# A change to a kernel

A Trainium2 kernel in Tile for eight cores. Each change is traced through the code before it is run; then its result is given, and at the end why.

## The inputs

From the reference program:

~~~python
kernel_name = 'mk_prb_d1_jaxref_r8_bf320b'
_drawn_inputs = setup_float32
def setup_float32(seed: int=0):
    np.random.seed(seed)
    _w = jnp.asarray
    def _L0_attn_setup():
        import jax, jax.numpy as jnp
        import numpy as np
        B, S, D, H = (2, 256, 256, 16)
        HD = D // H
        NEG = jnp.float32(-1000000000.0)
        key = jax.random.key(0)
        ks = jax.random.split(key, 6)
        slopes = np.array([2 ** (-8.0 * (i + 1) / H) for i in range(H)], dtype=np.float32)
        return {'hidden_states': jax.random.normal(ks[0], (B, S, D), jnp.float32), 'qkv_w': jax.random.normal(ks[1], (3 * D, D), jnp.float32) * (1.0 / np.sqrt(D)), 'qkv_b': jax.random.normal(ks[2], (3 * D,), jnp.float32) * 0.01, 'out_w': jax.random.normal(ks[3], (D, D), jnp.float32) * (1.0 / np.sqrt(D)), 'out_b': jax.random.normal(ks[4], (D,), jnp.float32) * 0.01, 'alibi_slopes': jnp.asarray(slopes)}
    _L0_attn_in = _L0_attn_setup()
    def _L0_ffn_setup():
        import jax, jax.numpy as jnp
        import numpy as np
        B, S, H = (1, 128, 256)
        F = 128
        E = 16
        K = 2
        NS = 1
        ROUTE_SCALE = 1.0
        key = jax.random.key(0)
        ks = jax.random.split(key, 8)
        def w(k, shape, fan_in):
            return jax.random.normal(k, shape, jnp.float32) * fan_in ** (-0.5)
        return {'hidden_states': jax.random.normal(ks[0], (B, S, H), jnp.float32), 'gate_w': w(ks[1], (H, E), H), 'expert_bias': jnp.zeros((E,), jnp.float32), 'shared_gate_w': w(ks[2], (H, F * NS), H), 'shared_up_w': w(ks[3], (H, F * NS), H), 'shared_down_w': w(ks[4], (F * NS, H), F * NS), 'experts_gate_up': w(ks[5], (E, H, 2 * F), H), 'experts_down': w(ks[6], (E, F, H), F)}
    _L0_ffn_in = _L0_ffn_setup()
    _d = {'L0_attn_hidden_states': _L0_attn_in['hidden_states'], 'L0_attn_qkv_w': _L0_attn_in['qkv_w'], 'L0_attn_qkv_b': _L0_attn_in['qkv_b'], 'L0_attn_out_w': _L0_attn_in['out_w'], 'L0_attn_out_b': _L0_attn_in['out_b'], 'L0_attn_alibi_slopes': _L0_attn_in['alibi_slopes'], 'L0_ffn_gate_w': _L0_ffn_in['gate_w'], 'L0_ffn_expert_bias': _L0_ffn_in['expert_bias'], 'L0_ffn_shared_gate_w': _L0_ffn_in['shared_gate_w'], 'L0_ffn_shared_up_w': _L0_ffn_in['shared_up_w'], 'L0_ffn_shared_down_w': _L0_ffn_in['shared_down_w'], 'L0_ffn_experts_gate_up': _L0_ffn_in['experts_gate_up'], 'L0_ffn_experts_down': _L0_ffn_in['experts_down']}
    _x0 = _d['L0_attn_hidden_states']
    _d['L0_attn_hidden_states'] = jax.random.normal(jax.random.fold_in(jax.random.key(0), 1), (2, 1024, 256), dtype=_x0.dtype)
    del _x0
    return _d
def setup_float32(seed=0):
    import zlib
    import numpy as np
    out = dict(_drawn_inputs(seed))
    spreads = {'L0_ffn_expert_bias': (0.0, 0.1)}
    factors = {'L0_attn_qkv_b': 5.958, 'L0_attn_out_b': 7.617}
    for name, (base, spread) in spreads.items():
        noise = np.random.default_rng([zlib.crc32(name.encode()), seed]).standard_normal(out[name].shape)
        drawn = base * np.exp(spread * noise) if base else spread * noise
        out[name] = jnp.asarray(drawn.astype(out[name].dtype))
    for name, factor in factors.items():
        out[name] = (out[name] * factor).astype(out[name].dtype)
    return out
def setup_inputs():
    return {k: jnp.asarray(v).astype(jnp.bfloat16) for k, v in setup_float32(0).items()}
~~~

## The kernel

This version passes the check below.

~~~python
import numpy as np
import ml_dtypes
import concourse.bass as bass
from concourse import mybir
from concourse.replica_groups import (
    CoreAddress,
    get_dma_mask_from_physical,
    logical_to_physical_core_id,
)
BF = mybir.dt.bfloat16
F32 = mybir.dt.float32
U32 = mybir.dt.uint32
ALU = mybir.AluOpType
ACTF = mybir.ActivationFunctionType
ENG = mybir.EngineType
S, D, NE, FF = 1024, 256, 16, 128
BOUND_A = 0.4
XNORM2 = 257.0 * 1.02
HEADROOM = 72.0
DEN_MIN = 7e-33
GROUP = [list(range(8))]
def input_shard_spec():
    return {"L0_attn_hidden_states": ("core_a", None, None)}
def _tables():
    ident = np.eye(128, dtype=np.float32)
    k, q = np.mgrid[0:128, 0:128]
    mask = np.where(k > q, -1e30, 0.0).astype(np.float32)
    sel = np.zeros((128, 17), np.float32)
    pos = np.zeros((3, S + 256), np.float32)
    t = np.arange(S)
    pos[0, 0:S], pos[1, 0:S], pos[2, 0:S] = (t // 128) * 128, t % 128, 1
    for g in range(4):
        sel[32 * g : 32 * g + 16, g] = 1
        sel[32 * g : 32 * g + 32, 4 + g] = 1
        sel[32 * g + 16 : 32 * g + 18, 8 + g] = 1
        sel[32 * g + 18 : 32 * g + 20, 12 + g] = 1
        sel[32 * g + 20, 16] = 1
        pos[2, S + 32 * g + 20] = 1
        for r in range(2):
            pos[r, S + 32 * g + 16 + r] = 1
            pos[r, S + 128 + 32 * g + 18 + r] = -1
    bf = ml_dtypes.bfloat16
    return np.concatenate([ident, mask, sel], axis=1).astype(bf), pos.astype(bf)
PRIO = ()
class _Buf:
    def __init__(self, pool, make):
        self.pool, self.make, self.users, self.slot, self.t = pool, make, [], None, None
class _Task:
    pass
class Sched:
    GAIN = 25
    TICK = 8192 / 2.4
    WANT = 3500
    COUNT = {"w": 2, "sc": 2, "av": 1}
    LAT = {"PE": 200, "ACT": 150, "DVE": 130, "POOL": 110, None: 0}
    def __init__(self):
        self.tasks = []
    def buf(self, pool, make):
        return _Buf(pool, make)
    def add(self, eng, dur, fn, deps, prio, at=0, acq=(), use=(), mode="f", after=(), cols=None):
        t = _Task()
        t.cols = cols
        t.alts = eng if isinstance(eng, dict) else {eng: dur}
        t.multi = isinstance(eng, dict)
        t.fn, t.deps, t.prio, t.at, t.acq, t.mode = fn, list(deps), prio, at, list(acq), mode
        t.after = list(after)
        t.start = t.end = t.eng = None
        t.idx = len(self.tasks)
        for b in list(acq) + list(use):
            b.users.append(t)
        self.tasks.append(t)
        return t
    def weigh(self, prio):
        if prio:
            assert len(prio) == len(self.tasks)
            for t, p in zip(self.tasks, prio):
                t.prio = p
    def run(self, free, warm):
        slots = {p: [None] * n for p, n in self.COUNT.items()}
        scores = sum(1 for t in self.tasks if t.mode == "r")
        free = dict(free)
        pemode = "f"
        todo = list(self.tasks)
        done = []
        def slot_time(pool, need):
            times = []
            for p in (pool,) + (("sc",) if pool == "w" and not scores else ()):
                for i, b in enumerate(slots[p]):
                    if b is None:
                        times.append((0, p, i))
                    elif all(u.end is not None for u in b.users):
                        times.append((max(u.end + self.LAT[u.eng] for u in b.users), p, i))
            times.sort(key=lambda x: x[0])
            return times[:need] if len(times) >= need else None
        while todo:
            cands = []
            for t in todo:
                if any(d.end is None for d in t.deps + t.after):
                    continue
                st = None
                base = t.at
                ok = True
                if t.acq:
                    st = slot_time(t.acq[0].pool, len(t.acq))
                    if st is None:
                        ok = False
                    else:
                        base = max(base, st[-1][0])
                if not ok:
                    continue
                best = None
                for e, d in t.alts.items():
                    r = base
                    for x in t.deps:
                        same = x.eng == e and e == "PE"
                        r = max(r, x.end + (0 if same else self.LAT[x.eng]))
                    s = max(r, free[e]) if e else r
                    if e == "PE" and t.mode != pemode:
                        d = d + 109
                    if best is None or s + d < best[0] + best[1]:
                        best = (s, d, e)
                cands.append((best, t, st))
            assert cands, [t.idx for t in todo]
            s0 = min(c[0][0] for c in cands)
            eng = next(c[0][2] for c in cands if c[0][0] == s0)
            pick = min((c for c in cands if c[0][2] == eng and c[0][0] <= s0 + (700 if eng else 0)), key=lambda c: (c[0][0] + self.GAIN * c[1].prio, c[1].idx))
            (s, d, e), t, st = pick
            t.start, t.end, t.eng = s, s + d, e
            if e:
                free[e] = s + d
            if e == "PE":
                pemode = t.mode
            if t.acq:
                scores -= t.mode == "r"
                for (_, p, i), b in zip(st, t.acq):
                    slots[p][i] = b
                    b.slot = (p, i)
            todo.remove(t)
            done.append(t)
        self.order = sorted((t for t in done if t.fn), key=lambda t: (t.start, t.idx))
        first_down = min((t.start for t in done if getattr(t, "down", False)), default=10**9)
        pe = [t for t in self.order if t.eng == "PE"]
        cols = {}
        for t in pe:
            k = int(t.end // self.TICK)
            cols[k] = cols.get(k, 0) + (t.cols if t.cols is not None else (t.end - t.start) * 1.95)
        fill = {}
        for u, t in zip(pe, pe[1:]):
            gap, early, k = t.start - u.end, t.start < first_down, int(t.start // self.TICK)
            if gap > 200:
                n = int((gap - 70) // 131)
                if not early:
                    n = min(n, max(0, -int((cols.get(k, 0) - self.WANT) // 256)))
                if n > 0:
                    fill[t.idx] = (n, early)
                    cols[k] = cols.get(k, 0) + 256 * n
        for t in self.order:
            if t.idx in fill:
                warm(fill[t.idx][0], 256, fill[t.idx][1])
            self.emit(t)
    def emit(self, t):
        for b in t.acq:
            b.t = b.make(*b.slot)
        t.fn(t.eng) if t.multi else t.fn()
def kernel(tc, ins, outs):
    nc = tc.nc
    full = {k: v[tuple(slice(None) for _ in v.shape)] for k, v in ins.items()}
    x = full["L0_attn_hidden_states"][0]
    out = outs[0]
    qkv_w, qkv_b = full["L0_attn_qkv_w"], full["L0_attn_qkv_b"]
    out_w, out_b = full["L0_attn_out_w"], full["L0_attn_out_b"]
    slopes = full["L0_attn_alibi_slopes"]
    gate_w, ebias = full["L0_ffn_gate_w"], full["L0_ffn_expert_bias"]
    sg_w, su_w, sd_w = (full["L0_ffn_shared_gate_w"], full["L0_ffn_shared_up_w"], full["L0_ffn_shared_down_w"])
    e_gu, e_dn = full["L0_ffn_experts_gate_up"], full["L0_ffn_experts_down"]
    np_const, np_pos = _tables()
    d_const = nc.inline_tensor(np_const, name="tbl_const")
    d_pos = nc.inline_tensor(np_pos, name="tbl_pos")
    d_comb = nc.dram_tensor("comb_bounce", [2, NE, 128], BF)
    with (
        tc.sbuf_pool(name="cst", bufs=1) as cst,
        tc.sbuf_pool(name="wk", bufs=4) as wk,
        tc.sbuf_pool(name="wb", bufs=17) as wb,
        tc.sbuf_pool(name="sm", bufs=8) as sm,
        tc.psum_pool(name="pss", bufs=1) as pss,
        tc.psum_pool(name="psw", bufs=1) as psw,
        tc.psum_pool(name="psa", bufs=1) as psa,
    ):
        def T(shape, dt, name):
            return cst.tile(shape, dt, name=name)
        pid_p = nc.gpsimd.partition_id()
        ip = pid_p % 4
        junk = T([128, 512], BF, "junk")
        xt = T([128, 8, D], BF, "xt")
        wn = T([64, 3, D], BF, "wn")
        const = T([128, 273], BF, "const")
        hl = T([3, S + 256], BF, "hl")
        colx = T([128, 2], F32, "colx")
        cold = T([128, 4], F32, "cold")
        R = T([4, 2, 4, 32], BF, "R")
        sla = T([128, 16], BF, "sla")
        vb = T([128, 64], BF, "vb")
        won = T([128, 2, D], BF, "won")
        gw = T([128, 2, NE], BF, "gw")
        eb = T([128, NE], BF, "eb")
        ob = T([128, D], BF, "ob")
        wgu = [T([128, 2, 2, D], BF, f"wgu{k}") for k in range(8)]
        wd = [T([128, 4, D], BF, f"wd{k}") for k in range(4)]
        wsh = T([128, 2, 2, FF], BF, "wsh")
        wsd = T([128, D], BF, "wsd")
        nc.vector.memset(junk[:], 0.0)
        nc.vector.memset(R[:], 0.0)
        xr = x.rearrange("(kb p) h -> p kb h", p=128)
        nc.sync.dma_start(out=xt[:, 0:2, :], in_=xr[:, 0:2, :])
        nc.scalar.dma_start(out=xt[:, 2:4, :], in_=xr[:, 2:4, :])
        nc.sync.dma_start(out=xt[:, 4:6, :], in_=xr[:, 4:6, :])
        nc.scalar.dma_start(out=xt[:, 6:8, :], in_=xr[:, 6:8, :])
        nc.gpsimd.dma_start(
            out=wn[:],
            in_=qkv_w.rearrange("(s r o) h -> r o s h", s=3, r=4)[bass.ds(ip, 1)].rearrange("u o s h -> (u o) s h"),
        )
        nc.gpsimd.dma_start(
            out=vb[:],
            in_=qkv_b[512:768].rearrange("(r n) -> r n", r=4)[bass.ds(ip, 1)].broadcast_to([128, 64]),
        )
        nc.scalar.dma_start(out=const[:], in_=d_const[:, :])
        nc.sync.dma_start(out=hl[:], in_=d_pos[:, :])
        for r in range(2):
            nc.sync.dma_start(out=R[:, r, :, 0:16], in_=qkv_b[256 * r : 256 * r + 256].rearrange("(hg g d) -> hg g d", g=4, d=16))
        nc.gpsimd.dma_start(out=sla[:], in_=slopes[:].rearrange("(o n) -> o n", o=1).broadcast_to([128, 16]))
        nc.sync.dma_start(out=wsh[:, :, 0, :], in_=sg_w.rearrange("(p c) f -> p c f", c=2))
        nc.sync.dma_start(out=wsh[:, :, 1, :], in_=su_w.rearrange("(p c) f -> p c f", c=2))
        gur = e_gu.rearrange("e (p c) f -> p e c f", c=2)
        dnr = e_dn.rearrange("e p f -> p e f")
        for k in range(8):
            nc.sync.dma_start(out=wgu[k][:], in_=gur[:, 2 * k : 2 * k + 2, :, :])
            if k == 0:
                nc.sync.dma_start(out=gw[:], in_=gate_w.rearrange("(p c) e -> p c e", c=2))
            if k == 1:
                nc.sync.dma_start(out=eb[:], in_=ebias[:].rearrange("(o n) -> o n", o=1).broadcast_to([128, NE]))
            if k % 2 == 0 and k:
                nc.sync.dma_start(out=wd[k // 2 - 1][:], in_=dnr[:, 2 * k - 4 : 2 * k, :])
            if k == 2:
                nc.sync.dma_start(out=wsd[:], in_=sd_w[:, :])
            if k == 4:
                nc.sync.dma_start(out=ob[:], in_=out_b[:].rearrange("(o n) -> o n", o=1).broadcast_to([128, D]))
            if k == 5:
                nc.sync.dma_start(out=won[:], in_=out_w.rearrange("(t p) h -> p t h", p=128))
        nc.sync.dma_start(out=wd[3][:], in_=dnr[:, 12:16, :])
        ident = const[:, 0:128]
        mask = const[:, 128:256]
        wqk = T([128, 2, 2, 4, 32], BF, "wqk")
        wvT = T([128, 2, 64], BF, "wvT")
        va = T([128, 8, 4, 17], BF, "va")
        ones = T([128, 128], BF, "ones")
        iota = T([128, NE], F32, "iota")
        epst = T([128, 1], F32, "epst")
        selh = T([128, 4], F32, "selh")
        fav = T([128, 16, 17], BF, "fav")
        nc.gpsimd.tensor_copy(selh[:], const[:, 260:264])
        snd = [T([128, 8, 64], BF, f"snd{t}") for t in range(2)]
        rcv = [T([128, 8, 64], BF, f"rcv{t}") for t in range(2)]
        mhalf = T([128, 8], F32, "mhalf")
        dume = T([128, 1], F32, "dume")
        gsb = T([128, 2, 128], BF, "gsb")
        gab = T([128, 16], BF, "gab")
        gx = T([128, 1], F32, "gx")
        nsl = T([128, 16], F32, "nsl")
        nb = T([128, 1], F32, "nb")
        negc = T([128, 1], F32, "negc")
        flg = T([128, 2, 16], BF, "flg")
        flagi = T([1, 1], mybir.dt.int32, "flagi")
        fbk = T([128, 8, 64], BF, "fbk")
        ve = T([128, 8], F32, "ve")
        nc.vector.memset(wqk[:], 0.0)
        nc.vector.memset(va[:, :, :, 16:17], 1.0)
        nc.vector.memset(ones[:], 1.0)
        nc.vector.memset(mhalf[:], -0.5)
        nc.vector.memset(epst[:], 1e-5)
        nc.vector.memset(dume[:], 0.0)
        for t in range(2):
            nc.vector.memset(snd[t][:], 0.0)
        nc.gpsimd.iota(iota[:], pattern=[[1, NE]], base=0, channel_multiplier=0, allow_small_or_imprecise_dtypes=True)
        pid_v = nc.vector.partition_id()
        iv, bv = pid_v % 4, (pid_v // 4) * 4
        mv = T([128, 8, 2], F32, "mv")
        rs = T([128, 8], F32, "rs")
        xn = T([128, 8, D], BF, "xn")
        xnT = T([128, 2, S], BF, "xnT")
        QK = T([128, 2, S], BF, "QK")
        xq = T([128, 2, 2, 128], BF, "xq")
        xo = T([128, 2, D], BF, "xo")
        xob = T([128, 2, D], F32, "xob")
        coli = T([128, 2], F32, "coli")
        combB = T([128, 2, NE, 128], BF, "combB")
        woT = T([128, 2, D], BF, "woT")
        po = psa.tile([128, 2, 256], F32, name="po")
        resA = T([128, D], BF, "resA")
        gathA = T([128, 8, D], BF, "gathA")
        gath = T([128, 8, D], BF, "gath")
        lraw = T([128, 3, NE], F32, "lraw")
        xoT = T([128, 2, 256], BF, "xoT")
        cm = T([128, 2, NE], BF, "rcm")
        nm = T([128, 2], F32, "nm")
        hr = T([128, 2], F32, "hr")
        rsc = T([128, 2, NE], F32, "rsc")
        sb = T([128, 2, NE], F32, "rsb")
        m8 = T([128, 2, 8], F32, "m8")
        i8 = T([128, 2, 8], U32, "i8")
        f8 = T([128, 2, 2], F32, "f8")
        o0 = T([128, 2, NE], F32, "o0")
        o1 = T([128, 2, NE], F32, "o1")
        dn = T([128, 2], F32, "dn")
        cT = T([16, 2, 128], BF, "cT")
        sch = Sched()
        coll = {}
        add = sch.add
        PE, ACT, DVE, POOL = "PE", "ACT", "DVE", "POOL"
        def slot(pool, shape, dt, name):
            def make(p, i):
                if p == "sc" and len(shape) != 3 or p == "sc" and pool == "sc" and shape != [128, 2, 512]:
                    pass
                elif p == "av":
                    return psa.tile(shape, dt, name=name, tag="av")
                elif p == pool:
                    return pools[p].tile(shape, dt, name=name, tag=f"{p}{i}")
                t = pss.tile([128, 2, 512], F32, name=name, tag=f"{p}{i}")[0 : shape[0], 0, :]
                n = int(np.prod(shape[1:]))
                t = (t if dt == F32 else t.bitcast(dt))[:, 0:n]
                ax = "abc"[: len(shape) - 1]
                return t.rearrange(f"p ({' '.join(ax)}) -> p {' '.join(ax)}", **dict(zip(ax, shape[1:])))
            return sch.buf(pool, make)
        pools = {"w": psw, "sc": pss}
        def warm(n, w=512, fresh=True):
            for _ in range(n):
                nc.tensor.matmul(po[:].rearrange("p t f -> p (t f)")[:, 512 - w :], junk[:, 0:128], junk[:, 0:w], start=fresh, stop=fresh, skip_group_check=True)
        sts = {}
        def bn(k):
            def f():
                sts[k] = sm.tile([128, 6], F32, name="st", tag="st")
                nc.vector.bn_stats(sts[k][:], xt[:, k, :])
            return f
        xarr = [11137, 11137, 11500, 11500, 12050, 12050, 12700, 12700]
        bnt = [add(DVE, 335, bn(k), [], k, at=xarr[k]) for k in range(8)]
        agt = [add(DVE, 75, (lambda k=k: nc.vector.bn_aggr(mv[:, k, :], sts[k][:])), [bnt[k]], k + 1.5) for k in range(8)]
        sqA = add(ACT, 190, lambda: nc.scalar.activation(rs[:, 0:4], mv[:, 0:4, 1], ACTF.Sqrt, bias=epst[:]), agt[:4], 0)
        tab = add(ACT, 1377, lambda: nc.scalar.activation(dume[:], dume[:], ACTF.Exp), [sqA], 2.4, at=14800)
        rcA = add(DVE, 94, lambda: nc.vector.reciprocal(rs[:, 0:4], rs[:, 0:4]), [sqA], 0)
        def rsB():
            nc.gpsimd.tensor_scalar(ve[:, 4:8], mv[:, 4:8, 1], 1e-5, None, ALU.add)
            nc.gpsimd.tensor_tensor(rs[:, 4:8], ve[:, 4:8], mhalf[:, 4:8], ALU.pow)
        rB = add(POOL, 1300, rsB, agt[4:], 0)
        rr = [rcA] * 4 + [rB] * 4
        apt = [
            add(DVE, 256, (lambda k=k: nc.vector.tensor_scalar(xn[:, k, :], xt[:, k, :], mv[:, k, 0:1], rs[:, k : k + 1], ALU.subtract, ALU.mult)), [rr[k]], 1 + k // 4 * 14)
            for k in range(8)
        ]
        bw = slot("sc", [128, 2, 3, 64], BF, "pw")
        def wT():
            for c in range(2):
                for s in range(3):
                    nc.tensor.transpose(bw.t[:, c, s, :], wn[:, s, bass.ds(c, 128, step=2)], ident[0:64, 0:64])
        def wE():
            nc.scalar.mul(wqk[:, :, 0, :, 0:16], bw.t[:, :, 0, :].rearrange("p c (g d) -> p c g d", d=16), 0.25)
            nc.scalar.copy(wqk[:, :, 1, :, 0:16], bw.t[:, :, 1, :].rearrange("p c (g d) -> p c g d", d=16))
            nc.scalar.copy(wvT[:], bw.t[:, :, 2, :])
        wTt = add(PE, 285, wT, [], 0, at=14000, acq=[bw])
        wEt = add(ACT, 474, wE, [wTt], 0, use=[bw])
        def colp():
            nc.gpsimd.tensor_scalar(R[:, 0, :, 0:16], R[:, 0, :, 0:16], 0.25, None, ALU.mult)
        def colX():
            for r in range(2):
                nc.vector.scalar_tensor_tensor(cold[:], sla[:, bass.ds(iv * 4, 4)], 1.0, const[:, 264 + 4 * r : 268 + 4 * r], ALU.mult, ALU.mult, accum_out=colx[:, r : r + 1])
        cp = add(POOL, 332, colp, [], 0, at=13200)
        cx = add(DVE, 170, colX, [], 2, at=14300)
        bc = slot("av", [128, 2, 4], BF, "pc")
        def colT():
            for r in range(2):
                nc.tensor.transpose(bc.t[:, r, :], R[:, r].rearrange("p g d -> p (g d)"), ident[0:4, 0:4])
        ct = add(PE, 120, colT, [cp], 1, acq=[bc])
        colt = add(DVE, 67, lambda: nc.vector.tensor_add(coli[:], bc.t[:, :, bass.ds(iv, 1)].rearrange("p r o -> p (r o)"), colx[:]), [ct, cx], 3, use=[bc])
        xT = {}
        for h in range(2):
            bt_ = [slot("w", [128, 512], BF, "pt") for _ in range(2)]
            for j in range(4):
                def tr(h=h, j=j, b=bt_):
                    for c in range(2):
                        nc.tensor.transpose(b[c].t[:, 128 * j : 128 * j + 128], xn[:, 4 * h + j, bass.ds(c, 128, step=2)], ident)
                kw = dict(acq=bt_) if j == 0 else dict(use=bt_)
                t0 = add(PE, 112, tr, [apt[4 * h + j]], 2 + h * 14, after=[t0] if j else (apt[6:7] if h else []), **kw)
            for c in range(2):
                def ev(eng, h=h, c=c, b=bt_[c]):
                    (nc.vector.tensor_copy if eng == DVE else nc.scalar.copy)(xnT[:, c, 512 * h : 512 * h + 512], b.t[:])
                xT[h, c] = add({DVE: 331, ACT: 478}, None, ev, [t0], 2 + h * 14, use=[bt_[c]])
        bg_ = slot("av", [128, 4, 128], F32, "pgr")
        def g0():
            for s in range(2):
                o = bg_.t[:, s, :]
                for c in range(2):
                    w = wqk[:, c, s].rearrange("p g d -> p (g d)")
                    nc.tensor.matmul(o, w, w, start=(c == 0), stop=False)
                r = R[:, s].rearrange("p g d -> p (g d)")
                nc.tensor.matmul(o, r, r, start=False, stop=True)
        def g2():
            for g in range(4):
                b = slice(32 * g, 32 * g + 32)
                nc.tensor.matmul(bg_.t[b, 2, 0:16], gsb[32 * g : 32 * g + 16, 0, b], gsb[32 * g : 32 * g + 16, 1, 32 * g : 32 * g + 16], start=True, stop=True, tile_position=(32 * g, 32 * g))
        def g4():
            for g in range(4):
                nc.tensor.matmul(bg_.t[:, 3, 16 * g : 16 * g + 16], const[:, 256 + g : 257 + g].broadcast_to([128, 128]), gab[:], start=True, stop=True)
        def g8():
            nc.vector.tensor_reduce(gx[:], bg_.t[:, 3, 0:64], mybir.AxisListType.X, ALU.max)
            nc.vector.scalar_tensor_tensor(negc[:], gx[:], -XNORM2 / (2 * BOUND_A), nb[:], ALU.mult, ALU.add)
            nc.vector.scalar_tensor_tensor(coli[:, 0:1], negc[:], const[:, 272:273], coli[:, 0:1], ALU.mult, ALU.add)
        def gsl():
            nc.vector.tensor_scalar(nsl[:], sla[:], float(S - 1), 0.0, ALU.mult, ALU.min)
            nc.vector.tensor_reduce(nb[:], nsl[:], mybir.AxisListType.X, ALU.min)
            nc.vector.tensor_scalar(nb[:], nb[:], HEADROOM - XNORM2 * 0.5 * BOUND_A, None, ALU.add)
        gs = add(DVE, 330, gsl, [], 2.7, at=16000)
        c = add(PE, 650, g0, [wEt, cp], 2.5, acq=[bg_], after=[ct])
        c = add(ACT, 264, lambda: nc.scalar.copy(gsb[:], bg_.t[:, 0:2, :]), [c], 2.5, use=[bg_])
        c = add(PE, 110, g2, [c], 2.5, use=[bg_])
        c = add(ACT, 95, lambda: nc.scalar.activation(gab[:], bg_.t[:, 2, 0:16], ACTF.Abs), [c], 2.5, use=[bg_])
        c = add(PE, 100, g4, [c], 2.5, use=[bg_])
        shift = add(DVE, 400, g8, [c, gs, colt], 2.7, use=[bg_])
        kt, qt, vt = {}, {}, {}
        for h in range(2):
            tok = slice(512 * h, 512 * h + 512)
            pr = 3 + 14 * h
            bk = slot("w" if h else "sc", [128, 512], F32, "pk")
            bq = slot("w" if h else "sc", [128, 512], F32, "pq")
            bv_ = slot("w", [128, 4, 64], F32, "pv")
            def kview(bk=bk):
                return bk.t[:]
            def pp0(b, r, tok=tok):
                nc.tensor.matmul(b.t[:], hl[:, S + 128 * r : S + 128 * r + 128], hl[:, tok], start=True, stop=False)
            def km(kview=kview, tok=tok, h=h):
                for c in range(2):
                    nc.tensor.matmul(kview(), wqk[:, c, 1].rearrange("p g d -> p (g d)"), xnT[:, c, tok], start=False, stop=(c == 1))
            def evac(eng, r, src, tok=tok):
                if eng == DVE:
                    nc.vector.tensor_scalar(QK[:, r, tok], src, coli[:, r : r + 1], None, ALU.add)
                else:
                    nc.scalar.activation(QK[:, r, tok], src, ACTF.Identity, bias=coli[:, r : r + 1])
            def ke(eng, kview=kview, evac=evac):
                evac(eng, 1, kview())
            def qm(bq=bq, tok=tok):
                for c in range(2):
                    nc.tensor.matmul(bq.t[:], wqk[:, c, 0].rearrange("p g d -> p (g d)"), xnT[:, c, tok], start=False, stop=(c == 1))
            def qe(eng, bq=bq, evac=evac):
                evac(eng, 0, bq.t[:])
            def vm(bv_=bv_, h=h):
                for j in range(4):
                    for c in range(2):
                        nc.tensor.matmul(bv_.t[:, j, :], xnT[:, c, 512 * h + 128 * j : 512 * h + 128 * j + 128], wvT[:, c, :], start=(c == 0), stop=(c == 1))
            def vec(bv_=bv_, h=h):
                nc.vector.tensor_add(
                    va[:, 4 * h : 4 * h + 4, :, 0:16],
                    bv_.t[:].rearrange("p k (g d) -> p k g d", d=16),
                    vb[:].rearrange("p (g d) -> p g d", d=16).unsqueeze(1).broadcast_to([128, 4, 4, 16]),
                )
            xs = [xT[h, 0], xT[h, 1]]
            k0 = add(PE, 263, lambda b=bk, f=pp0: f(b, 0), [], pr, acq=[bk], at=14300, after=[] if h == 0 else xs)
            k1 = add(PE, 526, km, [wEt, k0] + xs, pr, use=[bk])
            kt[h] = add({ACT: 571, DVE: 600}, None, ke, [k1, colt], pr, use=[bk])
            q0 = add(PE, 263, lambda b=bq, f=pp0: f(b, 1), [], pr + 0.1, acq=[bq], at=14300, after=[] if h == 0 else xs)
            q1 = add(PE, 526, qm, xs + [wEt, q0], pr + 0.1, use=[bq])
            qt[h] = add({ACT: 571, DVE: 600}, None, qe, [q1, shift], pr, use=[bq])
            v1 = add(PE, 280, vm, xs + [wEt], pr + 0.5, acq=[bv_])
            vt[h] = add(DVE, 335, vec, [v1], pr + 0.6, use=[bv_])
        oq = [
            add(DVE, 135, (lambda t=t: nc.vector.tensor_copy(xq[:, :, t, :], xnT[:, :, 512 * t : 512 * t + 512].rearrange("p c (i q) -> p c i q", i=4)[:, :, bass.ds(iv, 1), :].rearrange("p c o q -> p c (o q)"))),
                [xT[t, 0], xT[t, 1]], 3.5 + 14 * t)
            for t in range(2)
        ]
        ox = add(POOL, 550, lambda: nc.gpsimd.tensor_copy(xo[:], xt[:].rearrange("p (t i) h -> p t i h", t=2)[:, :, bass.ds(ip, 1), :].rearrange("p t o h -> p (t o) h")), [], 1, at=13200)
        xb = add(POOL, 1105, lambda: nc.gpsimd.tensor_add(xob[:], xo[:], ob[:].unsqueeze(1).broadcast_to([128, 2, D])), [ox], 30, at=17500)
        bx = slot("w", [128, 2, 2, 128], BF, "pxo")
        def xoTr():
            for c in range(2):
                for tt in range(2):
                    nc.tensor.transpose(bx.t[:, c, tt, :], xo[:, tt, bass.ds(c, 128, step=2)], ident)
        def xoE(eng):
            (nc.vector.tensor_copy if eng == DVE else nc.scalar.copy)(xoT[:], bx.t[:].rearrange("p c t q -> p c (t q)"))
        r0 = add(PE, 224, xoTr, [ox], 10, acq=[bx], at=14200)
        r1 = add({DVE: 331, ACT: 478}, None, xoE, [r0], 10, use=[bx])
        bl = slot("w", [128, 3, NE], F32, "pl")
        def plm():
            for tt in range(2):
                for c in range(2):
                    nc.tensor.matmul(bl.t[:, tt, :], xoT[:, c, 128 * tt : 128 * tt + 128], gw[:, c, :], start=(c == 0), stop=(c == 1))
            for c in range(2):
                nc.tensor.matmul(bl.t[:, 2, :], ones[:], gw[:, c, :], start=(c == 0), stop=(c == 1))
        r2 = add(PE, 170, plm, [r1], 10, acq=[bl], at=17500)
        r3 = add(DVE, 115, lambda: nc.vector.tensor_copy(lraw[:], bl.t[:]), [r2], 10, use=[bl])
        def ra():
            nc.vector.tensor_scalar(nm[:], mv[:].rearrange("p (t i) s -> p t i s", t=2)[:, :, bass.ds(iv, 1), 0].rearrange("p t o -> p (t o)"), -1.0, None, ALU.mult)
            nc.vector.tensor_scalar(hr[:], rs[:].rearrange("p (t i) -> p t i", t=2)[:, :, bass.ds(iv, 1)].rearrange("p t o -> p (t o)"), 0.5, None, ALU.mult)
        def rb():
            for tt in range(2):
                nc.vector.scalar_tensor_tensor(rsc[:, tt, :], lraw[:, 2, :], nm[:, tt : tt + 1], lraw[:, tt, :], ALU.mult, ALU.add)
        def rc_():
            for tt in range(2):
                nc.scalar.activation(rsc[:, tt, :], rsc[:, tt, :], ACTF.Tanh, scale=hr[:, tt : tt + 1])
        def each(f):
            return lambda: [f(tt) for tt in range(2)]
        P = 15
        c = add(DVE, 140, ra, [rB, rcA] + agt, P)
        c = add(DVE, 292, rb, [c, r3], P)
        c = add(ACT, 400, rc_, [c], P)
        c = add(DVE, 85, lambda: nc.vector.tensor_scalar(rsc[:], rsc[:], 0.5, 0.5, ALU.mult, ALU.add), [c], P)
        c = add(DVE, 102, lambda: nc.vector.tensor_add(sb[:], rsc[:], eb[:].unsqueeze(1).broadcast_to([128, 2, NE])), [c], P)
        c = add(DVE, 170, each(lambda tt: nc.vector.max(m8[:, tt, :], sb[:, tt, :])), [c], P)
        c = add(DVE, 170, each(lambda tt: nc.vector.max_index(i8[:, tt, :], m8[:, tt, :], sb[:, tt, :])), [c], P)
        c = add(DVE, 71, lambda: nc.vector.tensor_copy(f8[:], i8[:, :, 0:2]), [c], P)
        def oneh(tt):
            nc.vector.scalar_tensor_tensor(o0[:, tt, :], iota[:], f8[:, tt, 0:1], rsc[:, tt, :], ALU.is_equal, ALU.mult)
            nc.vector.scalar_tensor_tensor(o1[:, tt, :], iota[:], f8[:, tt, 1:2], rsc[:, tt, :], ALU.is_equal, ALU.mult)
        c = add(DVE, 584, each(oneh), [c], P)
        c = add(DVE, 170, each(lambda tt: nc.vector.scalar_tensor_tensor(o0[:, tt, :], o0[:, tt, :], 1.0, o1[:, tt, :], ALU.mult, ALU.add, accum_out=dn[:, tt : tt + 1])), [c], P)
        c = add(DVE, 70, lambda: nc.vector.tensor_scalar(dn[:], dn[:], 1e-20, 2.0, ALU.add, ALU.mult), [c], P)
        c = add(DVE, 81, lambda: nc.vector.reciprocal(dn[:], dn[:]), [c], P)
        c = add(DVE, 276, each(lambda tt: nc.vector.tensor_scalar(cm[:, tt, :], o0[:, tt, :], dn[:, tt : tt + 1], None, ALU.mult)), [c], P)
        bm = slot("w", [16, 2, 128], BF, "pcm")
        c = add(PE, 120, each(lambda tt: nc.tensor.transpose(bm.t[:, tt, :], cm[:, tt, :], ident)), [c], P, acq=[bm])
        def cTe():
            nc.vector.tensor_copy(cT[:], bm.t[:])
            nc.sync.dma_start(out=d_comb[:, :, :].rearrange("t e q -> e t q"), in_=cT[:])
            for t in range(2):
                nc.sync.dma_start(
                    out=combB[:, t].rearrange("p e q -> p (e q)"),
                    in_=d_comb[t].rearrange("(o e) q -> o (e q)", o=1).broadcast_to([128, 2048]),
                )
        c = add(DVE, 198, cTe, [c], P, use=[bm])
        comb = [add(None, 5600 + 1600 * t, None, [c], P) for t in range(2)]
        bs = {}
        WARR = [15000, 15800, 16600, 18000, 18800, 20400, 21600, 23200]
        def expert(k, t, prio):
            shared = k == 8
            bg = slot("w", [128, 2, 2, 128], F32, "pg")
            def mm():
                if shared:
                    for w in range(2):
                        for c in range(2):
                            nc.tensor.matmul(bg.t[:, :, w, :], wsh[:, c, w, :], xq[:, c], start=(c == 0), stop=(c == 1))
                else:
                    for j in range(2):
                        for w in range(2):
                            for c in range(2):
                                nc.tensor.matmul(bg.t[:, j, w, :], wgu[k][:, j, c, 128 * w : 128 * w + 128], xq[:, c, t, :], start=(c == 0), stop=(c == 1))
            def th():
                bs["t", k, t] = wk.tile([128, 2, 128], F32, name="t", tag="t")
                nc.scalar.activation(bs["t", k, t][:], bg.t[:, :, 0, :], ACTF.Tanh, scale=0.5)
            def fa():
                bs["a", k, t] = wk.tile([128, 2, 128], BF, name="a", tag="a")
                nc.vector.scalar_tensor_tensor(bs["a", k, t][:], bs["t", k, t][:], 1.0, bg.t[:, :, 0, :], ALU.add, ALU.mult)
            def fb():
                bs[k, t] = wb.tile([128, 2, 128], BF, name="b", tag="b")
                if shared:
                    nc.vector.scalar_tensor_tensor(bs[k, t][:], bs["a", k, t][:], 0.5, bg.t[:, :, 1, :], ALU.mult, ALU.mult)
                else:
                    nc.vector.tensor_mul(bs[k, t][:], bs["a", k, t][:], bg.t[:, :, 1, :])
            def fh(eng):
                h = wb.tile([128, 2, 128], BF, name="h", tag="h")
                (nc.gpsimd if eng == POOL else nc.vector).tensor_mul(h[:], bs[k, t][:], combB[:, t, 2 * k : 2 * k + 2, :])
                bs[k, t] = h
            p0 = add(PE, 528, mm, [oq[t]] if not shared else oq, prio, acq=[bg], at=14500 if shared else WARR[k])
            p1 = add(ACT, 264, th, [p0], prio - 2, use=[bg])
            p2 = add(DVE, 335, fa, [p1], prio - 2, use=[bg])
            p3 = add(DVE, 335, fb, [p2], prio - 2, use=[bg])
            if not shared:
                p3 = add({POOL: 625, DVE: 330}, None, fh, [p3, comb[t]], prio)
            return p3
        state = {"po": True}
        def down(k, t, prio, dep):
            def f():
                for j in range(2):
                    if k == 8:
                        tt, rw = j, wsd[:]
                    else:
                        tt, rw = t, wd[k // 2][:, 2 * (k % 2) + j, :]
                    nc.tensor.matmul(po[:, tt, :], bs[k, t][:, j, :], rw, start=state["po"], stop=False, skip_group_check=True)
                    state["po"] = False
            d = add(PE, 262, f, [dep], prio, at=0 if k == 8 else [18400, 20500, 23000, 25000][k // 2])
            d.down = True
            return d
        dA, dB = [], []
        order = [(k, 0) for k in range(8)] + [(8, 0)] + [(k, 1) for k in range(8)]
        for n, (k, t) in enumerate(order):
            e = expert(k, t, 22 + 2.0 * n)
            d = down(k, t, 26 + 1.2 * n if n < 9 else 42 + n, e)
            if k == 8 or t == 0:
                dA.append(d)
            if k == 8 or t == 1:
                dB.append(d)
        bo = slot("w", [128, 2, 2, 128], BF, "pwo")
        def woT_():
            for c in range(2):
                for t in range(2):
                    nc.tensor.transpose(bo.t[:, c, t, :], won[:, t, 128 * c : 128 * c + 128], ident)
        def woE(eng):
            (nc.vector.tensor_copy if eng == DVE else nc.scalar.copy)(woT[:], bo.t[:].rearrange("p c t o -> p c (t o)"))
        w0 = add(PE, 224, woT_, [], 35, acq=[bo], at=27000)
        w1 = add({DVE: 331, ACT: 478}, None, woE, [w0], 35, use=[bo])
        half_units = [
            [[(0, 0, 512)], [(1, 0, 384), (3, 384, 128)], [(2, 0, 256)]],
            [[(4, 0, 512)], [(5, 0, 384), (7, 384, 128)], [(6, 0, 256)]] + [[(kb, 0, 512)] for kb in range(4)],
        ]
        groups = [(h, u) for h in range(2) for u in half_units[h]]
        ng = len(groups)
        Ps = {}
        bav = [sch.buf("av", lambda p, i: psa.tile([128, 512], F32, name="av", tag="av")) for _ in range(2)]
        avs = {0: [], 1: []}
        def avv(h):
            return bav[h].t[:, 0:272].rearrange("p (q g d) -> p q g d", q=4, g=4)
        def fden(h):
            nc.vector.tensor_scalar(flg[:, h, :].rearrange("p (q g) -> p q g", g=4), avv(h)[:, :, :, 16], DEN_MIN, None, ALU.is_lt)
        hold = None
        for m, (h, pieces) in enumerate(groups):
            prio = 4 + 4.5 * m
            sc = [slot("sc", [128, 2, 512], F32, "sc") for _ in range(2)]
            width = sum(n for _, _, n in pieces)
            def fs(sc=sc, h=h, pieces=pieces):
                seen = set()
                for kb, off, n in pieces:
                    if kb >= 4 * h:
                        for hp in range(2):
                            for hh in range(2):
                                nc.tensor.matmul(sc[hp].t[:, hh, off : off + 128], ident, mask, start=(hp, hh) not in seen, stop=False, skip_group_check=True)
                                seen.add((hp, hh))
                q1 = 512 * h + 512
                for kb, off, n in pieces:
                    for hp in range(2):
                        for hh in range(2):
                            lo, hi = 32 * (2 * hp + hh), 32 * (2 * hp + hh) + 32
                            nc.tensor.matmul(sc[hp].t[:, hh, off : off + n], QK[lo:hi, 1, 128 * kb : 128 * kb + 128], QK[lo:hi, 0, q1 - n : q1],
                                             start=(hp, hh) not in seen, stop=True, tile_position=(lo, 0), skip_group_check=True)
                            seen.add((hp, hh))
            nd = sum(kb >= 4 * h for kb, _, _ in pieces)
            qk = [kt[h], qt[h], kt[0]]
            s0 = add(PE, 264 * nd + 109 + width // 2 + 10, fs, qk, prio, acq=sc, mode="r", cols=512 * nd + width)
            for hp in range(2):
                def fe(m=m, hp=hp, sc=sc, width=width):
                    Ps[m, hp] = wk.tile([128, 2, 512], BF, name="P", tag="P")
                    nc.scalar.activation(Ps[m, hp][:, :, 0:width], sc[hp].t[:, :, 0:width], ACTF.Exp)
                e0 = add(ACT, 51 + int(width / 0.6), fe, [s0, tab], prio + 0.1 * hp - 3, use=[sc[hp]])
                def fv(m=m, hp=hp, h=h, pieces=pieces, begin=(hp == 0 and (m == 0 or groups[m - 1][0] != h))):
                    av = avv(h)
                    for kb, off, n in pieces:
                        for qi in range(4 - n // 128, 4):
                            c0 = off + 128 * qi - (512 - n)
                            for hh in range(2):
                                g = 2 * hp + hh
                                nc.tensor.matmul(av[:, qi, g, :], Ps[m, hp][:, hh, c0 : c0 + 128], va[:, kb, g, :],
                                                 start=begin, stop=(kb == (3 if h else min(2, qi))), skip_group_check=True)
                                begin = False
                isf = hp == 0 and (m == 0 or groups[m - 1][0] != h)
                prev = avs[h][-1:]
                if hold is not None:
                    prev, hold = prev + [hold], None
                v0 = add(PE, width // 128 * 50, fv, [e0, vt[h], vt[0]] + prev, prio + 5, cols=width // 128 * 34, acq=[bav[h]] if isf else [], use=[] if isf else [bav[h]])
                avs[h].append(v0)
            if m == 2:
                fdA = add(DVE, 130, lambda: fden(0), [v0], 0, use=[bav[0]])
            if m == 5:
                hold = add(DVE, 130, lambda: fden(1), [v0], 0, use=[bav[1]])
                fdB = hold
        bfl = slot("w", [1, 32], F32, "pfl")
        c = add(PE, 60, lambda: nc.tensor.matmul(bfl.t[:], ones[:, 0:1], flg[:].rearrange("p h n -> p (h n)"), start=True, stop=True), [fdA, fdB], 0, acq=[bfl])
        fr = add(DVE, 110, lambda: nc.vector.tensor_reduce(flagi[:], bfl.t[:], mybir.AxisListType.X, ALU.max), [c], 0, use=[bfl])
        fqm = T([128, 128], BF, "fqm")
        fvg = T([128, 8, 16], BF, "fvg")
        fs = T([128, S], F32, "fs")
        fP = T([128, S], BF, "fP")
        fPT = T([128, 8, 128], BF, "fPT")
        fmk = T([128, 128], F32, "fmk")
        fqk = T([128, 128], F32, "fqk")
        fdt = T([128, 16], F32, "fdt")
        fnm = T([128, 1], F32, "fnm")
        fdn = T([128, 1], F32, "fdn")
        def exact():
            bank = bav[1].t
            ps, pt, pav = bank[:, 272:400], bank[:, 400:464].bitcast(BF), bank[:, 464:480]
            nc.gpsimd.iota(fqk[:], pattern=[[-1, 128]], base=0, channel_multiplier=1, allow_small_or_imprecise_dtypes=True)
            nc.gpsimd.iota(fdt[:], pattern=[[128, 16]], base=-1024, channel_multiplier=0, allow_small_or_imprecise_dtypes=True)
            with tc.For_i(0, 32, 1) as it:
                t, g = it // 4, it % 4
                nc.vector.tensor_scalar(fqm[:], QK[:, 0, bass.ds(t * 128, 128)], selh[:, bass.ds(g, 1)], None, ALU.mult)
                nc.vector.tensor_copy(fvg[:], va[:, :, bass.ds(g, 1), 0:16].rearrange("p k o d -> p k (o d)"))
                for kb in range(8):
                    nc.vector.tensor_scalar(fmk[:], fqk[:], fdt[:, bass.ds(t + 8 - kb, 1)], 0.0, ALU.add, ALU.min)
                    nc.tensor.matmul(ps, fqm[:], QK[:, 1, 128 * kb : 128 * kb + 128], start=True, stop=True, skip_group_check=True)
                    nc.vector.scalar_tensor_tensor(fs[:, 128 * kb : 128 * kb + 128], fmk[:], 1e30, ps, ALU.mult, ALU.add)
                nc.vector.tensor_reduce(fnm[:], fs[:], mybir.AxisListType.X, ALU.max)
                nc.vector.tensor_scalar(fnm[:], fnm[:], -1.0, None, ALU.mult)
                nc.scalar.activation(fP[:], fs[:], ACTF.Exp, bias=fnm[:], accum_out=fdn[:])
                nc.vector.reciprocal(fdn[:], fdn[:])
                for kb in range(8):
                    nc.tensor.transpose(pt, fP[:, 128 * kb : 128 * kb + 128], ident)
                    nc.vector.tensor_copy(fPT[:, kb, :], pt)
                for kb in range(8):
                    nc.tensor.matmul(pav, fPT[:, kb, :], fvg[:, kb, :], start=(kb == 0), stop=(kb == 7), skip_group_check=True)
                nc.vector.tensor_scalar(fbk[:].rearrange("p t (g d) -> p (t g) d", d=16)[:, bass.ds(it, 1), :].rearrange("p o d -> p (o d)"), pav, fdn[:], None, ALU.mult)
            nc.vector.tensor_copy(snd[0][:, bass.ds(bv, 4), :], fbk[:, 0:4, :])
            nc.vector.tensor_copy(fav[:, :, 0:16], fbk[:, 4:8, :].rearrange("p t (g d) -> p (t g) d", d=16))
            nc.vector.memset(fav[:, :, 16:17], 1.0)
            nc.vector.memset(va[:], 0.0)
            nc.tensor.matmul(bank[:, 0:272], ident, fav[:].rearrange("p n d -> p (n d)"), start=True, stop=False, skip_group_check=True)
        fval = {}
        def branch():
            fval["f"] = nc.values_load(flagi[0:1, 0:1], min_val=0, max_val=128)
            with tc.If(fval["f"] != 0, preferred_fallthrough_block=False):
                exact()
        rcs = {}
        for h in range(2):
            def n0(h=h):
                rcs[h] = sm.tile([128, 16], F32, name="rc", tag="rc")
                r = rcs[h][:].rearrange("p (t g) -> p t g", g=4)
                if h == 0:
                    nc.vector.tensor_scalar(r, avv(h)[:, :, :, 16], DEN_MIN, None, ALU.max)
                    nc.vector.reciprocal(r, r)
                else:
                    nc.vector.reciprocal(r, avv(h)[:, :, :, 16])
            def n1(h=h):
                nc.vector.tensor_mul(
                    snd[h][:, bass.ds(bv, 4), :].rearrange("p t (g d) -> p (t g) d", d=16),
                    avv(h)[:, :, :, 0:16].rearrange("p t g d -> p (t g) d"),
                    rcs[h][:].unsqueeze(2).broadcast_to([128, 16, 16]),
                )
            def ex(t=h):
                cc = coll["cc"]
                cc.remote_dma_broadcast_einops(rcv[t][:], snd[t][:], remote_sem=cc.sems[t], rearrange="R p S f -> S p R f")
                cc.wait_inc(cc.sems[t], 16, acquire=[rcv[t][:]])
            a0 = add(DVE, 165 + 190 * (h == 0), n0, avs[h][-1:], 0, use=[bav[h]])
            a1 = add(DVE, 335, n1, [a0], 0, use=[bav[h]])
            if h == 0:
                br = add(POOL, 250, branch, [a1, fr], 0)
            a2 = add(POOL, 150, ex, [a1, br], 0)
            a3 = add(None, 1100, None, [a2], 0)
            bp = slot("w", [128, 2, 128], F32, "pa")
            def op0(t=h, b=bp):
                for c in range(2):
                    for bb in range(2):
                        nc.tensor.matmul(b.t[:, c, :], rcv[t][:, 4 * bb + 2 * c : 4 * bb + 2 * c + 2, :].rearrange("p i f -> p (i f)"), ident, start=(bb == 0), stop=(bb == 1))
            ats = {}
            def op1(eng, t=h, b=bp, ats=ats):
                ats[t] = wk.tile([128, 2, 128], BF, name="at", tag="at")
                (nc.vector.tensor_copy if eng == DVE else nc.scalar.copy)(ats[t][:], b.t[:])
            def op2(t=h, ats=ats):
                for c in range(2):
                    nc.tensor.matmul(po[:, t, :], ats[t][:, c, :], woT[:, c, :], start=False, stop=(t == 1 and c == 1), skip_group_check=True)
            pp = 20 if h == 0 else 0
            b0 = add(PE, 268, op0, [a3], pp, acq=[bp])
            b1 = add({DVE: 335, ACT: 264}, None, op1, [b0], pp, use=[bp])
            b2 = add(PE, 262, op2, [b1, w1] + (dA if h == 0 else dB), pp)
            dst = resA[:] if h == 0 else gath[:, 0, :]
            rt = add(DVE, 335, (lambda t=h, dst=dst: nc.vector.tensor_add(dst, po[:, t, :], xob[:, t, :])), [b2, xb], pp)
            if h == 0:
                def sendA():
                    cc = coll["cc"]
                    cc.remote_dma_broadcast_einops(gathA[:], resA[:], remote_sem=cc.sems[2], repeat="R p f -> S p R f")
                    cc.wait_inc(cc.sems[2], 16, acquire=[gathA[:]])
                    for b in range(2):
                        nc.sync.dma_start(
                            out=out[b, 0:512, :].rearrange("(i p) h -> p i h", p=128),
                            in_=gathA[:, 4 * b : 4 * b + 4, :],
                        )
                add(POOL, 150, sendA, [rt], pp)
        sch.weigh(PRIO)
        with tc.manual_schedule(engines={ENG.PE, ENG.DVE, ENG.Activation, ENG.Pool}):
            nc.scalar.activation(dume[:], dume[:], ACTF.Sqrt)
            warm(11)
            with tc.collective(replica_groups=GROUP, shared_outs=[rcv[0][:], rcv[1][:], gathA[:], gath[:]], sems=4) as cc:
                coll["cc"] = cc
                sch.run({PE: 14000, ACT: 12460, DVE: 10400, POOL: 11750}, warm)
                for arm in tc.SwitchCoreId([ENG.Pool, ENG.SP], n=128):
                    r = arm.logical % 8
                    base = arm.logical - r
                    to_phys = logical_to_physical_core_id(base, arm.node_id_4)
                    to = CoreAddress.from_physical(to_phys)
                    def dmask(q):
                        return get_dma_mask_from_physical(logical_to_physical_core_id(base + q, arm.node_id_4), to_phys)
                    if r == 0:
                        cc.wait_entry_barrier(synchronizes=[gath[:]])
                        cc.wait_inc(cc.sems[3], sum(bin(dmask(q)).count("1") for q in range(1, 8)), acquire=[gath[:]])
                        for b in range(2):
                            nc.sync.dma_start(
                                out=out[b, 512:1024, :].rearrange("(i p) h -> p i h", p=128),
                                in_=gath[:, 4 * b : 4 * b + 4, :],
                            )
                    else:
                        cc.remote_dma(gath[:, r, :], gath[:, 0, :], remote_sem=cc.sems[3], pid=to.pnc, routing_id=to.rid, dma_engine_mask=dmask(r))
~~~

## The check

Each version is built for the chip and then run in the instruction-level simulator with its race detector on. The run must end, and the outputs must be finite and agree with the reference within bounds. A version can fail by a data race, a semaphore race, a deadlock, NaN or inf, wrong values, a read of memory that it has not written, or a refusal by the build. The simulator fills memory that was never written with NaN and refuses most reads of bytes that still belong to an earlier tile. Tile gives a tile its slot at its first write; tiles of one tag take their slots in the order in which the code first writes them, while other ready work may be reordered; a deadlock over slots is found when the kernel is built.

## Change 1, to the kernel above

~~~diff
--- before.py
+++ after.py
@@ -41,7 +41,25 @@
             pos[r, S + 128 + 32 * g + 18 + r] = -1
     bf = ml_dtypes.bfloat16
     return np.concatenate([ident, mask, sel], axis=1).astype(bf), pos.astype(bf)
-PRIO = ()
+PRIO = (
+    -208.83, -538.19, -354, -183.76, -18.3, 211.04, 41.66, 109.82, 31.12, 31.2, -80.12, 72.43, 102.63, 46.35, 304.12, 155.56,
+    -180.88, 60.54, 11.62, -116.26, -280.89, -10.29, 111.27, -99.04, -48.57, -34.56, 80.41, 98.33, -508.37, -114.23, 129.9, 73.08,
+    -112.45, 154.84, 126.7, -351.96, -124.56, -460.9, -233.92, -32.93, -373.19, -38.9, -157.64, -203.97, -123.25, -335.94, 218.83, 14.62,
+    54.91, -193.84, -275.44, 36.09, 82.06, -60.93, -216.52, 87.82, 60.71, 67.29, 60.48, -100.06, 162.95, -402.74, 266.75, 549.74,
+    -42.81, -525.45, -14.67, -70.8, -84.84, 56.75, 128.07, -205.26, -392.3, 1.88, 101.36, -69.84, -545.54, 13.95, 194.68, 114.69,
+    103.04, 155.82, 218.77, -185.37, 114.01, 227.07, 567.27, 107.29, -405.04, -255.13, -116.16, 139.51, 66.8, 133.21, -36.25, 259.69,
+    102.73, -512.25, 235.99, 139.5, 83.41, 85.29, -516.07, 184.58, 19.43, 134.09, 12.41, 114.04, 197.4, 144.22, -27.93, -181.65,
+    -43.71, 147.36, -0.92, 46.37, 98.78, 118.8, -221.06, 98.58, -55.84, 63.16, 127.49, 72.24, 60.26, -361.87, -40.22, -242.16,
+    172.96, -384.98, 59.34, -27.79, 90.19, -79.76, -470.58, -10.2, 15.58, -511.59, -366.54, 205.94, 60.19, 145.75, 125.35, 99.19,
+    112.22, 85, 169.11, 101.58, -486.55, -560.56, 9.82, -77.17, 574.72, 80.63, -166.94, 128.15, -195.09, 89.84, -40.71, 232.2,
+    -506.88, 118.85, 116.84, 53.07, 34.85, 135.35, -17.07, -82.37, -4.82, 158.73, -474.66, 31.93, 196.17, -173.15, 28.31, 250.47,
+    -122.53, 50.3, 20.01, -96.06, 15.95, 642.08, 289.17, 179.13, -328.44, 179.84, 205.62, 128.97, 119.81, 314.08, 7.81, -469.6,
+    -43.96, -54.82, 111.7, -44.02, -114.31, -36.11, 287.95, -483.36, 335.76, 89.1, -31.41, 56.81, -252.03, -216.43, -3.36, -24.43,
+    128.28, -124, 72.94, -204.35, -198.23, -372.51, 96.1, -97.75, -67.52, -60.17, -111.53, -115.72, 66.65, -48.65, 90.72, -81.65,
+    234.7, -154.82, -71.64, -402.98, 99.61, -75.36, 218.25, -22.82, 288.32, 252.93, 92.27, -95.03, 22.01, 638.79, 153.05, 64.57,
+    120.49, -255.24, 24.22, -333.18, 133.75, -124.75, 129.8, -179.52, -23.25, 127.88, -326.02, -85.69, 63.23, -156.26, 75.87, -8.57,
+    172.25, 190.95, 84.28, 74.1, -255.71, 49.03, -332.04, 209.23, 296.62, 250.33, -145.36, -72, -4.47,
+)
 class _Buf:
     def __init__(self, pool, make):
         self.pool, self.make, self.users, self.slot, self.t = pool, make, [], None, None
~~~

### Trace

1. The diff has one hunk. `PRIO = ()` becomes a tuple of numbers. No tile, bank, semaphore, pool tag, shape or index is edited. The only reader is `sch.weigh(PRIO)`, which overwrites `t.prio` for every task. The order that `run` emits on PE, ACT, DVE and POOL can therefore change, and with it the slot each PSUM buffer gets, the DVE/ACT/POOL choice of multi-engine tasks, and the `warm` fills.

2. Does `assert len(prio) == len(self.tasks)` hold? The tuple has 16 rows of 16 and a last row of 13, so 269.
   - Up to the projections: bn 8, aggr 8, sqA/tab/rcA/rB 4, apt 8, wT/wE 2, cp/cx 2, ct/colt 2 and xT 12 give 46. gs and the Gram chain add 7 for 53, and the projections add 16 for 69.
   - Routing: oq 2, ox/xb 2, r0 to r3 4, the vector chain 13, transpose and cTe 2, and comb 2 give 94.
   - Experts: 16 of 6 tasks and one of 5 give 195, and w0/w1 give 197.
   - Scores: 3 + 7 = 10 groups of 5 give 247, and fdA/fdB give 249.
   - Tail: the flag matmul and `fr` give 251. The two tail halves of 8, plus `br` and `sendA`, give 269.
   The assert holds.

3. Can the emission order break a data dependence? A task becomes a candidate only when `any(d.end is None for d in t.deps + t.after)` is false. Its start is at or after each dep's end, and every duration is positive. `self.order` sorts by start, so producers are emitted before consumers under any priorities. Tile derives the semaphores from that order.

4. Can `run` itself stop at `assert cands`? The "w" holders are the xT pair, bk/bq/bv, bx, bl, bm, bg, bo, bfl and bp. Each finishes through tasks that acquire no second "w" slot: bg needs th, fa and fb, and bq of h=1 needs `shift`, which uses "av". The "av" order is forced: `g0` has `after=[ct]`, `fv` of m=0 follows `qt[0]`, which follows `shift`, and bav[1] needs every user of bav[0]. The sc pair is released by two exps that need only `s0` and `tab`. No cycle among modelled slots appears.

5. PSUM flags under the new order. `state["po"]` is set when a down is emitted, so whichever down is first carries `start=True`. Early `warm` matmuls, with `fresh` true, precede `first_down`; later ones add zeros from `junk` with `start=False`. `op2` waits for `dA` or `dB`. The Trainium skill's PSUM page says `first_mm` clears a whole bank's bits for the quadrants written. Only the first down does that after the early fills, so no partial sum is lost. The `begin` flag of `fv` stays with hp 0 of the first group in each half, and the `prev` chain keeps that matmul first.

6. Fallback branch: `br` waits for `a1` of h=0 and for `fr`, and `a2` of both halves waits for `br`. `a1` of h=1 could be emitted before `br`, which would matter only with a non-zero flag. The scores are shifted to keep denominators above `DEN_MIN`, so the branch is expected untaken. Both sends remain behind it. Pool order is the same on all eight cores, so the remote waits meet in one sequence.

7. Slots the scheduler does not model: wk tags "t", "a", "P" and "at" have 4 buffers, wb has 17, sm has 8. "b" has 17 tiles, "h" 16, "st" 8, "rc" 2 and "at" 2, all within bounds. "t" and "a" live under a bg slot, at most 2 "w" plus 2 "sc" at once, so at most four are live.

8. "P" is the tight one: 20 tiles, 4 buffers, each freed by its `fv`. Is there an order with five P tiles open? The new score priorities are s0 -36.11, s1 -31.41, s2 -24.43, s3 -372.51, s4 -111.53, s5 -81.65, s6 -75.36, s8 64.57, s7 92.27 and s9 133.75. If s3, s4 and s5 all preceded s2, then e30, e31, e40 and e41 would fill the buffers. The next exp on ACT would wait for v30, which needs bav[1], which needs v2x, whose exps would stand later on ACT. That would be a deadlock.

9. What holds s3 back? It needs `kt[1]`, whose priority is 549.74, and `k1` of h=1, at 266.75. `kt[1]` yields on DVE or ACT to nearly everything that can start within 700 ns. Its inputs are late too: `apt[4:8]` waits for the 1300 ns `rB`. s0 waits for `shift`, and the s0, s1, s2 cycles take roughly 2800, 3000 and 1700 ns. The routing chain on DVE, with 130 ns gaps, keeps displacing `kt[1]` for several microseconds. The two orders lie close, and hand arithmetic does not settle which comes first.

10. If s0 to s2 go first, s3 to s6 follow in order. v30 (-97.75), v31 (-60.17) and v51 (-402.98) are drained eagerly. s8 before s7 keeps e80, e81, e70 and e71 open, which is exactly four once v61 has run. v61 is ready well before s9, so that order fits four buffers.

11. Forecast: count, data order, flags and modelled slots close. The riskiest access is the fifth P write in `fe`. What closes it is the late `kt[1]` in `qk = [kt[h], qt[h], kt[0]]`; if that comes early, the build finds a slot deadlock. A pass is somewhat more likely than that deadlock.

Verdict before the run: it passes the check (chance of passing: 60 in 100).

### Result

The version deadlocked.

~~~text
concourse.bass_interp.DeadlockException: Deadlock detected!
Tile P_815 (needed by I-816, InstActivation from kernel.py::663) is waiting for a slot of tag 'P' (without tag= or offset=, a tile's tag is its name) of pool 'wk' (bufs=4); all of that tag's slots are held by P_720, P_753, P_767, P_796.
Tile sc_833 (needed by I-836, InstMatmult from kernel.py::654) is waiting for a slot of tag 'sc0' of pool 'pss' (bufs=1); all of that tag's slots are held by sc_783.
If the tiles on a line above must be live at the same time, raise bufs= for their tag or give some of them another tag.
Core 0, ins I-837, InstMatmult from kernel.py::654 deadlocked waiting for instruction I-836, InstMatmult from kernel.py::654 to start in instruction I-837
Core 0, ins I-841, InstActivation from kernel.py::571 deadlocked waiting for instruction I-816, InstActivation from kernel.py::663 to start in instruction I-841
Core 0, ins I-842, InstMatmult from kernel.py::600 deadlocked waiting for instruction I-837, InstMatmult from kernel.py::654 to start in instruction I-842
Core 0, ins I-843, InstMatmult from kernel.py::600 deadlocked waiting for instruction I-842, InstMatmult from kernel.py::600 to start in instruction I-843
Core 0, ins I-845, InstTensorScalarPtr from kernel.py::574 deadlocked waiting for instruction I-841, InstActivation from kernel.py::571 to complete in instruction I-845
Core 0, ins I-847, InstActivation from kernel.py::663 deadlocked waiting for instruction I-836, InstMatmult from kernel.py::654 to complete in instruction I-847
Core 0, ins I-847, InstActivation from kernel.py::663 deadlocked waiting for instruction I-837, InstMatmult from kernel.py::654 to complete in instruction I-847
Core 0, ins I-847, InstActivation from kernel.py::663 deadlocked waiting for instruction I-816, InstActivation from kernel.py::663 to start in instruction I-847
[cut]
~~~

## Trying a fix

Step 8 found this: exp I-816 needs `P_815` while four `P` tiles stand open. It keeps `sc_783`, so I-836 and the PE work behind it stop. The repair must bound open groups at two: `fs` of group m follows the last `fv` of group m-2.

~~~diff
--- before.py
+++ after.py
@@ -657,5 +657,5 @@
             nd = sum(kb >= 4 * h for kb, _, _ in pieces)
             qk = [kt[h], qt[h], kt[0]]
-            s0 = add(PE, 264 * nd + 109 + width // 2 + 10, fs, qk, prio, acq=sc, mode="r", cols=512 * nd + width)
+            s0 = add(PE, 264 * nd + 109 + width // 2 + 10, fs, qk, prio, acq=sc, mode="r", cols=512 * nd + width, after=(avs[0] + avs[1])[2 * m - 3 : 2 * m - 2])
             for hp in range(2):
                 def fe(m=m, hp=hp, sc=sc, width=width):
~~~

At group m the two lists hold 2m tasks, so index 2m-3 is the last `fv` of group m-2; the slice is empty for m below 2. The `prev` chain and the single av slot then close every earlier group, leaving at most four `P` tiles. The task count stays 269, and no modelled slot cycle appears. The schedule shifts, so another fault behind this one remains possible, though less likely than a pass. Chance of passing: 82 in 100.

The patched version passed the check.

The pass confirms that holding `fs` back ends the slot deadlock with the tuple kept; the patched version was not run on a chip. It names no groups, and step 8's route through bav[1] stays unshown. "must bound open groups at two" is too strong: four open tiles suffice. The edge gives up scores running ahead of that `fv`; more buffers for `P` is another place, not run.

## Why change 1 failed

The new numbers are scheduling priorities, and `pick` adds `self.GAIN * c[1].prio`, 25 ns per unit. `Sched` models only `COUNT = {"w": 2, "sc": 2, "av": 1}`, so nothing in it counts the four buffers of tag `P`. With `PRIO = ()` the priorities in the code gave an order that passed; no rule protected it. `tc.manual_schedule` keeps PE and ACT in the emitted order, so an `fv` that would free a slot cannot pass a score matmul that stands before it on PE.

The likeliest set: the second `fv` of group 6 has priority 252.93, while the scores of groups 7, 8 and 9 have 92.27, 64.57 and 133.75. One P of group 6, two of group 8 and one of group 7 fill the tag, and group 7's second Exp is the fifth. The message does not name the groups, but the first write waiting for `sc0` is at line 654, the matmul of `QK`. Its group therefore has no mask matmul and is one of groups 6 to 9.

On a chip. The build stops while the instructions are being ordered, so no program exists and nothing reaches a chip.

The trace in hindsight. Step 8 asked the right question but followed only a route through bav[1]. Step 9 left it undecided, and the forecast rested the pass on a late `kt[1]`, which does not settle the order among groups 6 to 9.

Step 4 is wrong that the "av" order is forced. The first `fv` of group 3 has no dependence on half 0's `fv` tasks, so `bav[1]` could take the slot before `bav[0]`. The message does not show that this happened.

Step 10 does not hold. It said "v61 is ready well before s9, so that order fits four buffers", taking readiness for issue. With 252.93 against 133.75, `pick` charges v61 25 × 119.18, about 2980 ns, more than s9, far beyond the 700 ns window. Whenever both can start on PE within that window, s9 goes first. The step had already counted "exactly four once v61 has run", so v61 unrun makes five. The printed tuple showed this.

"v30 (-97.75), v31 (-60.17) and v51 (-402.98) are drained eagerly" also left out v40 and v41, at 66.65 and 90.72. The `prev` chain puts v51 behind both, so its own priority cannot drain it early.

The patched version makes the limit independent of the priorities: s8 waits for v61, and s9 for the last `fv` of group 7.

To carry over. When only a scheduler's priorities change, list every tile tag the scheduler does not model and compare each consumer's priority with those of the later tasks on its engine. A consumer that is ready but is emitted behind them keeps its slot held until they have been issued; if one of them waits, directly or through another engine, for a slot of that tag while all of that tag's slots are held by tiles whose consumers stand behind it, the order deadlocks.
